# Layer-0 FFN: the gate's high-part rounding moved from VectorE to ScalarE under a new semaphore, and early MoE routing placed ahead of the last two attention projections

A Trainium2 kernel in raw Bass, reviewed for correctness before it was run.

## The reference

~~~python
import numpy as np
import jax
import jax.numpy as jnp
def _softmax(x, axis=-1):
    return jax.nn.softmax(x, axis=axis)
def _gelu(x):
    return jax.nn.gelu(x, approximate=True)
def _silu(x):
    return jax.nn.silu(x)
def _sigmoid(x):
    return jax.nn.sigmoid(x)
def _layernorm(x, axis=-1, eps=1e-05):
    m = jnp.mean(x, axis=axis, keepdims=True)
    v = jnp.var(x, axis=axis, keepdims=True)
    return (x - m) / jnp.sqrt(v + eps)
def _scatter_add(tgt, idx, src, axis=0):
    return tgt.at[idx].add(src)
def _segment_sum(src, seg, n):
    return jax.ops.segment_sum(src, seg, n)
kernel_name = 'mk_xattn_ffn_d2_seqx_r4_53aaa3'
def setup_inputs(seed: int=0):
    np.random.seed(seed)
    _w = jnp.asarray
    def _rec_inputs():
        import jax
        import jax.numpy as jnp
        _rk = jax.random.key(seed)
        x = 7.22e-05 + 1 * jax.random.normal(jax.random.fold_in(_rk, 1), (4, 512, 256), jnp.float32)
        _lenS = 512 - jax.random.randint(jax.random.fold_in(_rk, 7), (4,), 0, max(1, 512 // 4) + 1, jnp.int32)
        _lenS2 = 64 - jax.random.randint(jax.random.fold_in(_rk, 8), (4,), 0, max(1, 64 // 4) + 1, jnp.int32)
        _ctx_1024P = jax.random.normal(jax.random.fold_in(_rk, 11), (4, 16, 256), jnp.float32)
        _ctx_1024c = jax.random.dirichlet(jax.random.fold_in(_rk, 511), 0.3 * jnp.ones((16,), jnp.float32), (4, 64))
        _ctx_1024t = jnp.einsum('bsk,bkd->bsd', _ctx_1024c, _ctx_1024P)
        _ctx_1024t = _ctx_1024t * jax.lax.rsqrt(jnp.mean(jnp.square(_ctx_1024t)) + 1e-12) * 0.953939
        ctx_1024 = -1.39393e-06 + 0.999914 * (_ctx_1024t + 0.3 * jax.random.normal(jax.random.fold_in(_rk, 611), (4, 64, 256), jnp.float32))
        _validS = jnp.arange(512)[None, :] < _lenS[:, None]
        _validS2 = jnp.arange(64)[None, :] < _lenS2[:, None]
        _causal = jnp.tril(jnp.ones((512, 512), dtype=bool))
        mask_1x1xSxS2_ik1 = jnp.where(jnp.broadcast_to(_validS2[0:1, None, None, :], (1, 1, 512, 64)), 1, 0).astype(jnp.int32)
        return (x, ctx_1024, mask_1x1xSxS2_ik1)
    x, ctx_1024, mask_1x1xSxS2_ik1 = _rec_inputs()
    def _L0_xattn_setup():
        import jax, jax.numpy as jnp
        import numpy as np
        EPS = 1e-05
        def layernorm(x, g, b):
            mu = jnp.mean(x, axis=-1, keepdims=True)
            var = jnp.var(x, axis=-1, keepdims=True)
            return (x - mu) * jax.lax.rsqrt(var + EPS) * g + b
        DIM = 256
        CTX = 256
        HEADS = 12
        DHEAD = 64
        INNER = HEADS * DHEAD
        B = 4
        F = 512
        J = 256
        key = jax.random.key(seed)
        ks = jax.random.split(key, 8)
        s = lambda d: 1.0 / np.sqrt(d)
        return {'x': jax.random.normal(ks[0], (B, F, DIM), jnp.float32), 'tab_x': jax.random.normal(ks[1], (B, J, CTX), jnp.float32), 'tab_g': jnp.ones((CTX,), jnp.float32), 'tab_b': jnp.zeros((CTX,), jnp.float32), 'vid_g': jnp.ones((DIM,), jnp.float32), 'vid_b': jnp.zeros((DIM,), jnp.float32), 'Wq': jax.random.normal(ks[2], (DIM, INNER), jnp.float32) * s(DIM), 'Wk': jax.random.normal(ks[3], (CTX, INNER), jnp.float32) * s(CTX), 'Wv': jax.random.normal(ks[4], (CTX, INNER), jnp.float32) * s(CTX), 'q_g': jnp.ones((INNER,), jnp.float32), 'q_b': jnp.zeros((INNER,), jnp.float32), 'k_g': jnp.ones((INNER,), jnp.float32), 'k_b': jnp.zeros((INNER,), jnp.float32), 'Wo': jax.random.normal(ks[5], (INNER, DIM), jnp.float32) * s(INNER), 'bo': jnp.zeros((DIM,), jnp.float32)}
    _L0_xattn_all = _L0_xattn_setup()
    _L0_xattn_in = {k: v for k, v in _L0_xattn_all.items() if k in ('tab_g', 'tab_b', 'vid_g', 'vid_b', 'Wq', 'Wk', 'Wv', 'q_g', 'q_b', 'k_g', 'k_b', 'Wo', 'bo')}
    del _L0_xattn_all
    def _L0_ffn_setup():
        import jax, jax.numpy as jnp
        import numpy as np
        D_IN, D_HID = (256, 1024)
        def _ternary(key, shape):
            return jax.random.randint(key, shape, -1, 2).astype(jnp.float32)
        def _tlin(x, w, s):
            return jnp.einsum('bsi,oi->bso', x, w) * s
        key = jax.random.key(seed)
        ks = jax.random.split(key, 12)
        inv = lambda fan: 1.0 / np.sqrt(fan).astype(np.float32)
        return {'x': jax.random.normal(ks[0], (4, 512, D_IN), dtype=jnp.float32), 'w1_w': _ternary(ks[1], (D_HID, D_IN)), 'w1_s': jax.random.uniform(ks[2], (D_HID,), dtype=jnp.float32) * inv(D_IN), 'w2_w': _ternary(ks[3], (D_HID, D_IN)), 'w2_s': jax.random.uniform(ks[4], (D_HID,), dtype=jnp.float32) * inv(D_IN), 'h1_w': _ternary(ks[5], (D_HID, D_HID)), 'h1_s': jax.random.uniform(ks[6], (D_HID,), dtype=jnp.float32) * inv(D_HID), 'h2_w': _ternary(ks[7], (D_HID, D_HID)), 'h2_s': jax.random.uniform(ks[8], (D_HID,), dtype=jnp.float32) * inv(D_HID), 'w3_w': _ternary(ks[9], (D_IN, D_HID)), 'w3_s': jax.random.uniform(ks[10], (D_IN,), dtype=jnp.float32) * inv(D_HID)}
    _L0_ffn_all = _L0_ffn_setup()
    _L0_ffn_in = {k: v for k, v in _L0_ffn_all.items() if k in ('w1_w', 'w1_s', 'w2_w', 'w2_s', 'h1_w', 'h1_s', 'h2_w', 'h2_s', 'w3_w', 'w3_s')}
    del _L0_ffn_all
    def _L1_xattn_setup():
        import jax, jax.numpy as jnp
        import numpy as np
        D_MODEL = 256
        NUM_HEADS = 16
        D_K = D_MODEL // NUM_HEADS
        B, S = (4, 512)
        key = jax.random.key(seed)
        ks = jax.random.split(key, 12)
        std = 1.0 / np.sqrt(D_MODEL)
        mk = lambda k: jax.random.normal(k, (D_MODEL, D_MODEL), jnp.float32) * std
        return {'q': jax.random.normal(ks[0], (B, S, D_MODEL), jnp.float32), 'k': jax.random.normal(ks[1], (B, S, D_MODEL), jnp.float32), 'v': jax.random.normal(ks[2], (B, S, D_MODEL), jnp.float32), 'mask': jax.random.randint(ks[3], (1, 1, S, S), 0, 2, jnp.int32), 'Wq': mk(ks[4]), 'bq': jnp.zeros((D_MODEL,), jnp.float32), 'Wk': mk(ks[5]), 'bk': jnp.zeros((D_MODEL,), jnp.float32), 'Wv': mk(ks[6]), 'bv': jnp.zeros((D_MODEL,), jnp.float32), 'Wo': mk(ks[7]), 'bo': jnp.zeros((D_MODEL,), jnp.float32)}
    _L1_xattn_all = _L1_xattn_setup()
    _L1_xattn_in = {k: v for k, v in _L1_xattn_all.items() if k in ('Wq', 'bq', 'Wk', 'bk', 'Wv', 'bv', 'Wo', 'bo')}
    del _L1_xattn_all
    def _L1_ffn_setup():
        import jax, jax.numpy as jnp
        import numpy as np
        D = 256
        N_EXP = 8
        TOP_K = 1
        key = jax.random.key(seed)
        ks = jax.random.split(key, 7)
        s = 0.02
        return {'x': jax.random.normal(ks[0], (4, 512, D), jnp.float32), 'gate_w': jax.random.normal(ks[1], (D, N_EXP), jnp.float32) * s, 'gate_b': jnp.zeros((N_EXP,), jnp.float32), 'w1': jax.random.normal(ks[2], (N_EXP, D, 4 * D), jnp.float32) * s, 'b1': jnp.zeros((N_EXP, 4 * D), jnp.float32), 'w2': jax.random.normal(ks[3], (N_EXP, 4 * D, D), jnp.float32) * s, 'b2': jnp.zeros((N_EXP, D), jnp.float32)}
    _L1_ffn_all = _L1_ffn_setup()
    _L1_ffn_in = {k: v for k, v in _L1_ffn_all.items() if k in ('gate_w', 'gate_b', 'w1', 'b1', 'w2', 'b2')}
    del _L1_ffn_all
    return {'x': x, 'ctx_1024': ctx_1024, 'mask_1x1xSxS2_ik1': mask_1x1xSxS2_ik1, 'L0_xattn_tab_g': _L0_xattn_in['tab_g'], 'L0_xattn_tab_b': _L0_xattn_in['tab_b'], 'L0_xattn_vid_g': _L0_xattn_in['vid_g'], 'L0_xattn_vid_b': _L0_xattn_in['vid_b'], 'L0_xattn_Wq': _L0_xattn_in['Wq'], 'L0_xattn_Wk': _L0_xattn_in['Wk'], 'L0_xattn_Wv': _L0_xattn_in['Wv'], 'L0_xattn_q_g': _L0_xattn_in['q_g'], 'L0_xattn_q_b': _L0_xattn_in['q_b'], 'L0_xattn_k_g': _L0_xattn_in['k_g'], 'L0_xattn_k_b': _L0_xattn_in['k_b'], 'L0_xattn_Wo': _L0_xattn_in['Wo'], 'L0_xattn_bo': _L0_xattn_in['bo'], 'L0_ffn_w1_w': _L0_ffn_in['w1_w'], 'L0_ffn_w1_s': _L0_ffn_in['w1_s'], 'L0_ffn_w2_w': _L0_ffn_in['w2_w'], 'L0_ffn_w2_s': _L0_ffn_in['w2_s'], 'L0_ffn_h1_w': _L0_ffn_in['h1_w'], 'L0_ffn_h1_s': _L0_ffn_in['h1_s'], 'L0_ffn_h2_w': _L0_ffn_in['h2_w'], 'L0_ffn_h2_s': _L0_ffn_in['h2_s'], 'L0_ffn_w3_w': _L0_ffn_in['w3_w'], 'L0_ffn_w3_s': _L0_ffn_in['w3_s'], 'L1_xattn_Wq': _L1_xattn_in['Wq'], 'L1_xattn_bq': _L1_xattn_in['bq'], 'L1_xattn_Wk': _L1_xattn_in['Wk'], 'L1_xattn_bk': _L1_xattn_in['bk'], 'L1_xattn_Wv': _L1_xattn_in['Wv'], 'L1_xattn_bv': _L1_xattn_in['bv'], 'L1_xattn_Wo': _L1_xattn_in['Wo'], 'L1_xattn_bo': _L1_xattn_in['bo'], 'L1_ffn_gate_w': _L1_ffn_in['gate_w'], 'L1_ffn_gate_b': _L1_ffn_in['gate_b'], 'L1_ffn_w1': _L1_ffn_in['w1'], 'L1_ffn_b1': _L1_ffn_in['b1'], 'L1_ffn_w2': _L1_ffn_in['w2'], 'L1_ffn_b2': _L1_ffn_in['b2']}
def reference(x, ctx_1024, mask_1x1xSxS2_ik1, L0_xattn_tab_g, L0_xattn_tab_b, L0_xattn_vid_g, L0_xattn_vid_b, L0_xattn_Wq, L0_xattn_Wk, L0_xattn_Wv, L0_xattn_q_g, L0_xattn_q_b, L0_xattn_k_g, L0_xattn_k_b, L0_xattn_Wo, L0_xattn_bo, L0_ffn_w1_w, L0_ffn_w1_s, L0_ffn_w2_w, L0_ffn_w2_s, L0_ffn_h1_w, L0_ffn_h1_s, L0_ffn_h2_w, L0_ffn_h2_s, L0_ffn_w3_w, L0_ffn_w3_s, L1_xattn_Wq, L1_xattn_bq, L1_xattn_Wk, L1_xattn_bk, L1_xattn_Wv, L1_xattn_bv, L1_xattn_Wo, L1_xattn_bo, L1_ffn_gate_w, L1_ffn_gate_b, L1_ffn_w1, L1_ffn_b1, L1_ffn_w2, L1_ffn_b2):
    import jax
    import jax.numpy as jnp
    def _L0_xattn_ref(x, tab_x, tab_g, tab_b, vid_g, vid_b, Wq, Wk, Wv, q_g, q_b, k_g, k_b, Wo, bo):
        import jax, jax.numpy as jnp
        import numpy as np
        EPS = 1e-05
        def layernorm(x, g, b):
            mu = jnp.mean(x, axis=-1, keepdims=True)
            var = jnp.var(x, axis=-1, keepdims=True)
            return (x - mu) * jax.lax.rsqrt(var + EPS) * g + b
        DIM = 256
        CTX = 256
        HEADS = 12
        DHEAD = 64
        INNER = HEADS * DHEAD
        B = 4
        F = 512
        J = 256
        scale = DHEAD ** (-0.5)
        kv_in = layernorm(tab_x, tab_g, tab_b)
        q = layernorm(layernorm(x, vid_g, vid_b) @ Wq, q_g, q_b)
        k = layernorm(kv_in @ Wk, k_g, k_b)
        v = kv_in @ Wv
        split = lambda t: t.reshape(t.shape[0], t.shape[1], HEADS, DHEAD).transpose(0, 2, 1, 3)
        q, k, v = (split(q) * scale, split(k), split(v))
        sim = jnp.einsum('bhid,bhjd->bhij', q, k)
        attn = jax.nn.softmax(sim, axis=-1)
        out = jnp.einsum('bhij,bhjd->bhid', attn, v)
        out = out.transpose(0, 2, 1, 3).reshape(x.shape[0], x.shape[1], INNER)
        return out @ Wo + bo
    def _L0_ffn_ref(x, w1_w, w1_s, w2_w, w2_s, h1_w, h1_s, h2_w, h2_s, w3_w, w3_s):
        import jax, jax.numpy as jnp
        import numpy as np
        D_IN, D_HID = (256, 1024)
        def _ternary(key, shape):
            return jax.random.randint(key, shape, -1, 2).astype(jnp.float32)
        def _tlin(x, w, s):
            return jnp.einsum('bsi,oi->bso', x, w) * s
        h = jax.nn.silu(_tlin(x, w1_w, w1_s)) * _tlin(x, w2_w, w2_s)
        h = jax.nn.gelu(_tlin(h, h1_w, h1_s), approximate=False)
        h = jax.nn.gelu(_tlin(h, h2_w, h2_s), approximate=False)
        return _tlin(h, w3_w, w3_s)
    def _L1_xattn_ref(q, k, v, mask, Wq, bq, Wk, bk, Wv, bv, Wo, bo):
        import jax, jax.numpy as jnp
        import numpy as np
        D_MODEL = 256
        NUM_HEADS = 16
        D_K = D_MODEL // NUM_HEADS
        B, S = (4, 512)
        N = q.shape[0]
        def proj(x, W, b):
            y = x @ W.T + b
            return y.reshape(N, -1, NUM_HEADS, D_K).transpose(0, 2, 1, 3)
        qh, kh, vh = (proj(q, Wq, bq), proj(k, Wk, bk), proj(v, Wv, bv))
        scores = jnp.einsum('bhqd,bhkd->bhqk', qh, kh) / jnp.sqrt(jnp.float32(D_K))
        scores = jnp.where(mask == 0, jnp.float32(-1000000000.0), scores)
        attn = jax.nn.softmax(scores, axis=-1)
        x = jnp.einsum('bhqk,bhkd->bhqd', attn, vh)
        x = x.transpose(0, 2, 1, 3).reshape(N, -1, NUM_HEADS * D_K)
        return x @ Wo.T + bo
    def _L1_ffn_ref(x, gate_w, gate_b, w1, b1, w2, b2):
        import jax, jax.numpy as jnp
        import numpy as np
        D = 256
        N_EXP = 8
        TOP_K = 1
        b, s, d = x.shape
        xf = x.reshape(-1, d)
        logits = xf @ gate_w + gate_b
        pb = jax.nn.softmax(logits, axis=-1)
        _, idx = jax.lax.top_k(pb, TOP_K)
        sel = jnp.any(idx[:, :, None] == jnp.arange(N_EXP)[None, None, :], axis=1)
        weights = pb * sel
        def expert_step(acc, params):
            w1e, b1e, w2e, b2e, wgt = params
            h = jax.nn.gelu(xf @ w1e + b1e, approximate=False)
            y = h @ w2e + b2e
            return (acc + wgt[:, None] * y, None)
        out0 = jnp.zeros_like(xf)
        out, _ = jax.lax.scan(expert_step, out0, (w1, b1, w2, b2, weights.T))
        return out.reshape(b, s, d)
    x = x + _L0_xattn_ref(_layernorm(x, axis=-1), ctx_1024, L0_xattn_tab_g, L0_xattn_tab_b, L0_xattn_vid_g, L0_xattn_vid_b, L0_xattn_Wq, L0_xattn_Wk, L0_xattn_Wv, L0_xattn_q_g, L0_xattn_q_b, L0_xattn_k_g, L0_xattn_k_b, L0_xattn_Wo, L0_xattn_bo)
    x = x + _L0_ffn_ref(_layernorm(x, axis=-1), L0_ffn_w1_w, L0_ffn_w1_s, L0_ffn_w2_w, L0_ffn_w2_s, L0_ffn_h1_w, L0_ffn_h1_s, L0_ffn_h2_w, L0_ffn_h2_s, L0_ffn_w3_w, L0_ffn_w3_s)
    x = x + _L1_xattn_ref(_layernorm(x, axis=-1), ctx_1024, ctx_1024, mask_1x1xSxS2_ik1, L1_xattn_Wq, L1_xattn_bq, L1_xattn_Wk, L1_xattn_bk, L1_xattn_Wv, L1_xattn_bv, L1_xattn_Wo, L1_xattn_bo)
    x = x + _L1_ffn_ref(_layernorm(x, axis=-1), L1_ffn_gate_w, L1_ffn_gate_b, L1_ffn_w1, L1_ffn_b1, L1_ffn_w2, L1_ffn_b2)
    return x
_drawn_inputs = setup_inputs
def setup_inputs(seed=0):
    import zlib
    import numpy as np
    out = dict(_drawn_inputs(seed))
    spreads = {'L0_xattn_tab_g': (1.0, 0.2),
     'L0_xattn_tab_b': (0.0, 0.1),
     'L0_xattn_vid_g': (1.0, 0.2),
     'L0_xattn_vid_b': (0.0, 0.1),
     'L0_xattn_q_g': (1.0, 0.2),
     'L0_xattn_q_b': (0.0, 0.1),
     'L0_xattn_k_g': (1.0, 0.2),
     'L0_xattn_k_b': (0.0, 0.1),
     'L0_xattn_bo': (0.0, 0.1),
     'L1_xattn_bq': (0.0, 0.1),
     'L1_xattn_bk': (0.0, 0.1),
     'L1_xattn_bv': (0.0, 0.1),
     'L1_xattn_bo': (0.0, 0.1),
     'L1_ffn_gate_b': (0.0, 0.1),
     'L1_ffn_b1': (0.0, 0.1),
     'L1_ffn_b2': (0.0, 0.1)}
    factors = {}
    for name, (base, spread) in spreads.items():
        noise = np.random.default_rng([zlib.crc32(name.encode()), seed]).standard_normal(out[name].shape)
        drawn = base * np.exp(spread * noise) if base else spread * noise
        out[name] = jnp.asarray(drawn.astype(out[name].dtype))
    for name, factor in factors.items():
        out[name] = (out[name] * factor).astype(out[name].dtype)
    return out
~~~

## The kernel before

This version passed the check below.

Parts that the change does not touch are left out, as marked.

~~~python
from contextlib import ExitStack
import numpy as np
import concourse.bass as bass
from concourse import mybir
F32 = mybir.dt.float32
F32R = mybir.dt.float32r
BF16 = mybir.dt.bfloat16
I32 = mybir.dt.int32
U32 = mybir.dt.uint32
ALU = mybir.AluOpType
ACT = mybir.ActivationFunctionType
AX = mybir.AxisListType
P = 128
B, S, D = 4, 512, 256
KEYS = 64
ROWS = B * KEYS
TT = S // P
NT = B * TT
KD = D // P
H0, DH0 = 12, 64
INNER = H0 * DH0
PAIRS = H0 // 2
HALF = INNER // 2
HP = H0 // 2
# ... lines 25 to 29 left out
HID = 1024
KH = HID // P
E = 8
TURN = 4
HS = P // 2
MT = NT + E // 2
FIRST = (B - 1) * TT
EARLY = -(-(FIRST * P - E * (P - 1)) // P)
LATER = MT - EARLY
EH, LH = 2 * EARLY, 2 * LATER
FULL = (2 * (NT - EARLY) - E) // 2 + 1 if (2 * (NT - EARLY) - E) % 2 else (2 * (NT - EARLY) - E) // 2
ORDER = [n for pair in zip(range(FULL), range(FULL, LATER - 1)) for n in pair] + [LATER - 1]
HALVES = [1] * EARLY + [2 if FULL <= _n < LATER - 1 else 1 for _n in ORDER]
WHOLE = set(range(EARLY)) | {EARLY + t for t, _n in enumerate(ORDER) if _n < FULL}
FIRST_LOAD = [sum(HALVES[:t]) for t in range(MT + 1)]
SLOT_OF = [t for t in range(MT) for _ in range(HALVES[t])]
LOADS = len(SLOT_OF) - EARLY
LOAD_RING = 6
PAIRED = [t for t in range(MT) if HALVES[t] == 2]
EXP_COLS = KD * HID + KH
EPS = 1e-5
MASKED = 2.0 ** 100
DE = D + E
PAD = 32
COLS, NCOLS = {}, 0
# ... lines 55 to 59 left out
ROW_AT, NROWS = {}, 0
# ... lines 61 to 63 left out
CONST_AT, NCONST = {}, 0
# ... lines 65 to 68 left out
F_HID = 3 * KH
RING = 6
NOBODY = 2.0 * NT * P
BITS = 2 * HID
def after(eng, sem, turn, per_turn, n):
    eng.wait_ge(sem, turn * per_turn + (n + 1))
class Order:
    def __init__(self, eng, sem, turn=None, per_turn=0):
        self.eng, self.sem, self.turn, self.per_turn, self.n = eng, sem, turn, per_turn, 0
    def mark(self, ins):
        ins.then_inc(self.sem, 1)
        self.n += 1
    def join(self):
        if self.turn is None:
            self.eng.wait_ge(self.sem, self.n)
        else:
            after(self.eng, self.sem, self.turn, self.per_turn, self.n)
# ... lines 86 to 90 left out
def build(nc, x, ctxt, mask, cols_d, rows_d, const_d, wk0_d, wv0_d, wq0_d, wo0_d, wk1_d, wv1_d, wq1_d, wo1_d,
          fw1_d, fw2_d, fh1_d, fh2_d, fw3_d, gate_w_d, wo1n_d, ew1_d, ew2_d, eb2_d, eb1_d, rows_d2, ffn_copy, out):
    top = ExitStack()
    with top:
# ... lines 95 to 97 left out
        def sem(name):
            return top.enter_context(nc.semaphore(name))
# ... lines 100 to 240 left out
        ps = top.enter_context(nc.psum_tensor("ps", [P, 8, 512], F32))
# ... lines 242 to 317 left out
        def normalise(pool, dst, batch, done, done_turn, per_turn, first, src=x_res):
# ... lines 319 to 321 left out
            pool.tensor_tensor(dst, src[:, bass.ts(batch, TT), :], wide(mean_all[:, bass.ts(batch, TT)]),
                               ALU.subtract).then_inc(done, 1)
            after(pool, done, done_turn, per_turn, first + 1)
            pool.nop(nofuse=True)
# ... lines 326 to 338 left out
        LAST = B - 1
        UNIT_BANKS = (1, 6, 7)
        M_BANKS = ((2, 7), (3, 4))
        PER_BANK = 2
        VT_UNITS = PAIRS // PER_BANK
        VW_UNITS = PAIRS // PER_BANK
        ACT_UNITS = VT_UNITS + B * VW_UNITS + 1
# ... lines 346 to 684 left out
        def attn0_scalar(act):
# ... lines 686 to 703 left out
            def probabilities(b, first):
                for g in range(first, first + 2):
                    act.wait_ge(a_pT_full, PAIRS * b + g + 1)
                    if g == 0 and b:
                        act.wait_ge(a_o_full, TT * b)
                    nc.scalar.activation(a_pT[:, g, :], ps[:, g % 2, :], ACT.Identity).then_inc(a_pT_out, 1)
            def unit(u, dst):
                act.wait_ge(p_unit, u + 1)
# ... lines 712 to 724 left out
            for k in range(KD):
                src = ps[:, 2, k * ROWS:(k + 1) * ROWS]
                nc.scalar.activation(cT[:, k, :], src, ACT.Identity).then_inc(p_ct, 2)
                for half in range(2):
                    nc.scalar.activation(cT2[:, k, :, half, :], src.rearrange("p (b s) -> p b s", b=B), ACT.Identity)\
                        .then_inc(p_ct, 1)
            rows_in(0)
            act.wait_ge(p_gram, 2)
            nc.scalar.activation(gram[:].rearrange("p k n -> p (k n)"), ps[:, 3, :], ACT.Identity).then_inc(p_g_out, 1)
            columns(0)
            act.wait_ge(p_cols, 3)
# ... lines 736 to 740 left out
            for g in range(PAIRS):
                act.wait_ge(p_m_full, g + 1)
                nc.scalar.activation(m_all[:, :, :, 2 * g * KEYS:(2 * g + 1) * KEYS],
                                     ps[:, M_BANKS[g % 2][0], :].rearrange("p (c b k) -> p b c k", c=KD, b=B),
                                     ACT.Identity).then_inc(p_even, 1)
            for i in range(PAIRS // 2):
                act.wait_ge(p_c_full, i + 1)
# ... lines 748 to 781 left out
            for j in range(TT):
# ... lines 783 to 787 left out
                nc.scalar.activation(a_pT[:, TT:PAIRS, tokens],
                                     ps[:, 2 * (j % 2) + 1, 0:(PAIRS - TT) * P].rearrange("p (g n) -> p g n", n=P),
                                     ACT.Identity).then_inc(a_pT_out, 1)
        def attn0_vector(dve):
            order = Order(dve, p_dve)
# ... lines 793 to 920 left out
            query_var(1)
            steps = bit_steps(Order(dve, f_check_own[0]), 0, (fh1, fw1, fw2))
            for b in range(1, LAST):
                subtract_max(b, 0)
# ... lines 925 to 970 left out
        def keep_moments(pool, turn, norm):
            pool.nop(nofuse=True)
            nc.gpsimd.tensor_tensor(rstd_all[:, bass.ts(turn, TT)], var_eps[:, 0:TT], con("minus_half", TT),
                                    ALU.pow).then_inc(norm, 1)
            pool.tensor_copy(mean_all[:, bass.ts(turn, TT)], mean_var[:, 0:TT, 0]).then_inc(norm, 1)
        def ring_bank(n):
            return 2 + n % RING
        def ring_free(pe, turn, n):
            n -= RING
            if n < 0:
                if n >= -TT:
                    after(pe, f_y_taken, turn, TT, n + TT)
            elif n < 2 * KH:
                after(pe, *((f_up_taken, turn, KH) if n % 2 else (f_act_out, turn, F_HID)), n // 2 + 1)
            else:
                after(pe, f_act_out, turn, F_HID, KH + n - 2 * KH + 1)
        F_MM = 4 * KH + TT
        RANKS_EARLY, RANKS_LAST, RANKS_AT, POOL_LOGITS = 5, 1, 2 * P, 7
        LATE = 2
        scalar_out, g_own, g_end, hot_ready, placed, consts_ready, route_full, rows_last, scalar_in, tensor_in = (
            sem(n) for n in ("scalar_out", "g_own", "g_end", "hot_ready", "placed", "consts_ready", "route_full",
                             "rows_last", "scalar_in", "tensor_in"))
        c_z, c_x_full, c_x_out, c_q_full, c_q_out, c_s_full, c_sub, c_exp, c_inv, c_prob, c_pT_full, c_pT_out, \
            c_pv_full, c_pv_out, c_wo_full, c_wo_taken, c_keys, c_values, c_bo, c_var, c_norm, c_shift, c_xn, c_s_own = (sem("c_" + n) for n in (
                "z", "x_full", "x_out", "q_full", "q_out", "s_full", "sub", "exp", "inv", "prob", "pT_full", "pT_out",
                "pv_full", "pv_out", "wo_full", "wo_taken", "keys", "values", "bo", "var", "norm", "shift", "xn",
                "s_own"))
        ld_fold, gate_full, fold_out, g_part_full, g_part_out, gate_ready, g_pool_own = (
            sem(n) for n in ("ld_fold", "gate_full", "fold_out", "g_part_full", "g_part_out", "gate_ready",
                             "g_pool_own"))
        def first_or(buffers, b):
            return buffers[0] if b == 0 else buffers[1 + b % (len(buffers) - 1)]
        def ffn_columns(pe, b, bank):
            after(pe, f_in, b, 2, 2)
            after(pe, f_x_lo, b, KD, 0)
            for k in range(KD):
                for j in range(TT):
                    ins = nc.tensor.transpose(ps[:, bank + k, j * P:(j + 1) * P], x_in[:, j, k * P:(k + 1) * P], ident)
                ins.then_inc(f_tp_full, 1)
        def ffn_split(dve, b, bank):
            for k in range(KD):
                after(dve, f_tp_full, b, KD, k + 1)
                nc.vector.tensor_copy(f_xT[0][:, k, :], ps[:, bank + k, :]).then_inc(f_x_hi, 1)
                after(dve, f_x_hi, b, KD, k + 1)
                nc.vector.tensor_tensor(f_xT[1][:, k, :], ps[:, bank + k, :], f_xT[0][:, k, :].bitcast(F32),
                                        ALU.subtract).then_inc(f_x_lo, 1)
        def ffn_sync(sp):
            sp.wait_ge(a_o_full, NT)
            sp.wait_ge(f_bits_or, 1)
            sp.dma_start(fh2[:], ffn_copy[4]).then_inc(ld_h2, 16)
        def ffn_gpsimd(pool):
            for i in range(B):
                after(pool, f_tp_full, i, KD, KD)
                normalise(pool, x_in[:], (i + 1) % B, f_in, i + 1, 2, 0)
                if i == LAST:
                    attn1_keys(pool, 0)
                    attn1_keys(pool, 1)
                after(pool, f_var, i, TT, TT)
                keep_moments(pool, i, f_norm)
                tiles = slice(i * TT, (i + 1) * TT)
                after(pool, f_norm, i, 2, 2)
                pool.tensor_tensor(shift_in[:, tiles], mean_all[:, tiles], rstd_all[:, tiles], ALU.mult)\
                    .then_inc(shift_own, 1)
# ... lines 1034 to 1036 left out
        def ffn_tensor(pe):
# ... lines 1038 to 1047 left out
            def step(one_pass, out, w, x, w_at, x_at, k, swap):
                for part in range(2):
                    wk = w[:, k, w_at].bitcast(F32R) if one_pass else w[:, k, w_at]
                    xk = x[part][:, k, x_at]
                    xk = xk if one_pass else xk.bitcast(F32)
                    ins = nc.tensor.matmul(out, *((xk, wk) if swap else (wk, xk)),
                                           start=(k == 0 and part == 0),
                                           stop=(k == w.shape[1] - 1 and part == 1))
                return ins
            def two_products(exact, outs, w, x, w_ats, x_ats, signal, ready, swap=False):
# ... lines 1058 to 1076 left out
            for i in range(B):
                after(pe, f_x_lo, i, KD, KD)
                for o in range(KH):
                    for n, w in ((2 * o, fw1), (2 * o + 1, fw2)):
# ... lines 1081 to 1083 left out
                        product(first, ps[:, ring_bank(n), :], w, f_xT, slice(o * P, (o + 1) * P),
                                slice(0, S), f_mm_full)
                for at_, w, src in ((2 * KH, fh1, f_ha), (3 * KH, fh2, f_hb)):
                    if w is fh2 and i == 0:
                        all_partitions_bits(pe, 1, 0)
                        pe.wait_ge(f_checked, 2)
                        second = pe.value_load(inexact[0:1, 1:2])
                    flag = first if w is fh1 else second
                    parts = [slice(o * P, (o + 1) * P) for o in range(KH)]
                    ring_free(pe, i, at_)
                    ring_free(pe, i, at_ + 1)
                    two_products(flag, [ps[:, ring_bank(at_ + o), :] for o in range(2)], w, src, parts[0:2],
                                 [slice(0, S)] * 2, f_mm_full,
                                 lambda k: after(pe, f_split, i, F_HID, at_ - 2 * KH + k + 1))
                    for o in range(2, KH):
                        ring_free(pe, i, at_ + o)
                        product(flag, ps[:, ring_bank(at_ + o), :], w, src, parts[o], slice(0, S), f_mm_full)
                        if w is fh2 and i == LAST and o == 3:
                            after(pe, f_in, B, 2, 2)
                            attn1_columns(pe, 0)
                        if w is fh2 and i == LAST and o == 5:
                            attn1_queries(pe, 0)
                if i + 1 < B:
                    ffn_columns(pe, i + 1, 0)
                tokens = [slice(j * P, (j + 1) * P) for j in range(TT)]
                ring_free(pe, i, 4 * KH)
                ring_free(pe, i, 4 * KH + 1)
                two_products(second, [ps[:, ring_bank(4 * KH + j), 0:D] for j in range(2)], fw3, f_ha,
                             [slice(0, D)] * 2, tokens[0:2], f_mm_full,
                             lambda k: after(pe, f_split, i, F_HID, 2 * KH + k + 1), swap=True)
                for j in range(2, TT):
                    ring_free(pe, i, 4 * KH + j)
                    product(second, ps[:, ring_bank(4 * KH + j), 0:D], fw3, f_ha, slice(0, D), tokens[j],
                            f_mm_full, swap=True)
        def ffn_scalar(act):
            for i in range(B):
                for m in range(F_HID):
                    o = m % KH
                    n = 2 * o if m < KH else m + KH
                    after(act, f_mm_full, i, F_MM, n + 1)
                    after(act, f_split, i, F_HID, max(m - 2, 0))
                    nc.scalar.activation(f_raw[:, m % 3, :], ps[:, ring_bank(n), :],
                                         ACT.Silu if m < KH else ACT.Gelu,
                                         scale=col(("w1_s", "h1_s", "h2_s")[m // KH], o)).then_inc(f_act_out, 1)
                    if i == LAST and m == 2 * KH + 3:
                        attn1_columns_out(act, 0)
                    if i == LAST and m == 2 * KH + 5:
                        attn1_queries_out(act, 0)
        def ffn_vector(dve):
            for i in range(B):
                order = Order(dve, f_dve, i, F_HID + 3 * TT)
                for m in range(F_HID):
                    o = m % KH
                    raw = f_raw[:, m % 3, :]
                    if m < KH:
                        after(dve, f_mm_full, i, F_MM, 2 * o + 2)
                        after(dve, f_act_out, i, F_HID, m + 1)
                        nc.vector.scalar_tensor_tensor(raw, ps[:, ring_bank(2 * o + 1), :], col("w2_s", o), raw,
                                                       ALU.mult, ALU.mult).then_inc(f_up_taken, 1)
                        after(dve, f_up_taken, i, KH, o + 1)
                    else:
                        after(dve, f_act_out, i, F_HID, m + 1)
                    hi, lo = (part[:, o, :] for part in (f_hb if m // KH == 1 else f_ha))
                    order.step(nc.vector.tensor_copy(hi, raw))
                    nc.vector.tensor_tensor(lo, raw, hi.bitcast(F32), ALU.subtract).then_inc(f_split, 1)
                    if m == KH - 1 and i == 0:
                        dve.wait_ge(ld_h2, 16)
                        for _ in bit_steps(Order(dve, f_check_own[1]), 1, (fh2, fw3)):
                            pass
                    if m == 2 * KH - 1 and i == 0:
                        take_bits(dve, 1, 0)
                if i + 1 < B:
                    ffn_split(dve, i + 1, 0)
                for j in range(TT):
                    after(dve, f_mm_full, i, F_MM, 4 * KH + j + 1)
                    x_tile = x_res[:, i * TT + j, :]
                    nc.vector.tensor_tensor(f_tmp[:, j % 2, :], ps[:, ring_bank(4 * KH + j), 0:D], row("s3"), ALU.mult)\
                        .then_inc(f_y_taken, 1)
                    after(dve, f_y_taken, i, TT, TT - 1 + j + 1)
                    if j == 0:
                        after(dve, f_norm, i, 2, 0)
                    order.step(nc.vector.tensor_tensor(x_tile, x_tile, f_tmp[:, j % 2, :], ALU.add))
                    moments(order, j, [x_tile])
                    add_eps(j).then_inc(f_var, 1)
                order.end()
        def attn1_columns(pe, b):
            if b:
                pe.wait_ge(c_z, TT * b)
            for k in range(KD):
                if b and k == 1:
                    pe.wait_ge(g_part_out, b)
                for j in range(TT):
                    ins = nc.tensor.transpose(ps[:, k, j * P:(j + 1) * P], x_in[:, j, k * P:(k + 1) * P], ident)
                ins.then_inc(c_x_full, 1)
        def gate_part(pe, b):
# ... lines 1179 to 1186 left out
        def gate_part_out(act, b):
            act.wait_ge(g_part_full, b + 1)
            nc.scalar.activation(gate_x[b][:], ps[:, 1, 0:P], ACT.Identity).then_inc(g_part_out, 1)
        def attn1_queries(pe, b):
            pe.wait_ge(c_x_out, KD * (b + 1))
# ... lines 1192 to 1196 left out
        def attn1_columns_out(act, b):
            for k in range(KD):
                act.wait_ge(c_x_full, KD * b + k + 1)
                nc.scalar.activation(first_or(c_xT, b)[:, k, :], ps[:, k, :], ACT.Identity).then_inc(c_x_out, 1)
        def attn1_queries_out(act, b):
            for o in range(NG1):
                act.wait_ge(c_q_full, NG1 * b + o + 1)
                nc.scalar.activation(first_or(c_qT, b)[:, o, :], ps[:, o, :], ACT.Identity, scale=DH1 ** -0.5,
                                     bias=scaled[:, 2 * PAIRS + o:2 * PAIRS + o + 1]).then_inc(c_q_out, 1)
        def b2_loads(t):
# ... lines 1207 to 1209 left out
        def expert_of(n):
            return e_expert[0:1, n:n + 1] if n < EARLY else expert[0:1, n - EARLY:n - EARLY + 1]
        def gather(pool, t):
            u = t % TURN
            if t >= TURN:
                pool.wait_ge(e_y_out, t - TURN + 1)
            found = rows_d2[0:FIRST * P, :] if t < EARLY else rows_d2
            pool.indirect_dma_start(xs[:, u, :], None, found,
                                    bass.IndirectOffsetOnAxis(ap=token_in[:, t:t + 1], axis=0))\
                .then_inc(e_gathered[u], 16)
        def attn1_sync(sp):
# ... lines 1221 to 1238 left out
            for t in range(MT):
# ... lines 1240 to 1257 left out
                if t >= TURN:
                    sp.wait_ge(e_sum, t - TURN + 1)
                else:
                    sp.wait_ge(rows_stored, 16 * 2 * LAST)
                if t in PAIRED:
# ... lines 1263 to 1267 left out
                for h, e in enumerate(experts):
                    part = half_rows(h) if t not in WHOLE else slice(0, P)
                    sp.dma_start(eb2[part, u, :], eb2_d[bass.ts(e, 1), :].broadcast_to([part.stop - part.start, D]))\
                        .then_inc(e_b2[u], 16)
# ... lines 1272 to 1367 left out
        def attn1_tensor(pe):
# ... lines 1369 to 1389 left out
            def probabilities(b, first, n):
                if first == 0:
                    pe.wait_ge(c_prob, TT * (b + 1))
                    if b + 2 < B:
                        pe.wait_ge(c_q_out, NG1 * (b + 3))
                    else:
                        pe.wait_ge(g_part_out, B)
                for m in range(first, first + n):
# ... lines 1398 to 1404 left out
            def heads(b):
                pe.wait_ge(c_values, NG1 * (b + 1))
                pe.wait_ge(c_pT_out, PAIRS1 * (b + 1))
                for o in range(NG1):
# ... lines 1409 to 1412 left out
                    ins.then_inc(c_pv_full, 1)
            def project(b, j):
                n = b * TT + j
                if j == 0:
# ... lines 1417 to 1425 left out
            def fold():
# ... lines 1427 to 1432 left out
                for i in range(2):
                    for k in range(KD):
                        ins = nc.tensor.matmul(ps[:, 6, (2 + i) * PAD:(2 + i) * PAD + E],
                                               bo1_wide[:, k, :] if i else con("ones", P), gate_w[:, k, 0:E],
                                               start=(k == 0), stop=(k == KD - 1))
                ins.then_inc(gate_full, 1)
# ... lines 1439 to 1473 left out
            for b in range(B):
# ... lines 1475 to 1479 left out
                if b >= 2:
                    project(b - 2, 0)
                    project(b - 2, 1)
                if b < LAST:
                    attn1_queries(pe, b + 1)
                scores(b, 2)
                if b >= 1:
                    probabilities(b - 1, 0, 2)
                scores(b, 3)
                if b == 0:
                    fold()
                if b >= 1:
                    probabilities(b - 1, 2, 2)
                if b >= 2:
                    project(b - 2, 2)
                if b >= 1:
                    probabilities(b - 1, 4, 2)
                if b >= 2:
                    project(b - 2, 3)
                if b >= 1:
                    probabilities(b - 1, 6, 2)
                    heads(b - 1)
            gate_parts()
            for j in range(TT):
                project(B - 2, j)
            probabilities(LAST, 0, 8)
            pe.wait_ge(consts_ready, 8)
            early_ranks()
            heads(LAST)
            project(LAST, 0)
            project(LAST, 1)
            project(LAST, 2)
            project(LAST, 3)
            pe.wait_ge(scalar_out, 1)
            pe.wait_ge(tensor_in, 1)
            slot_products(ps[:, 1, 160:160 + 2 * EARLY], slice(0, FIRST), e_hi_hot, slice(1, 3), EARLY)
            pe.wait_ge(placed, 2)
            last_ranks()
        def attn1_scalar(act):
            def exponential(b, j):
                act.wait_ge(c_sub, TT * b + j + 1)
                nc.scalar.activation(c_tok[b % 2][:, j], c_tok[b % 2][:, j], ACT.Exp).then_inc(c_exp, 1)
            def rows_in(b):
                act.wait_ge(shift_ready, b + 1)
                act.wait_ge(c_x_full, KD * b)
                for j in range(TT):
                    t = b * TT + j
                    nc.scalar.activation(x_in[:, j, :], x_res[:, t, :], ACT.Identity, scale=rstd_all[:, t:t + 1],
                                         bias=shift_in[:, t:t + 1]).then_inc(c_z, 1)
            def rows_out(b, first=0, n=TT):
                act.wait_ge(c_shift, 2 * (b + 1))
                for t in range(b * TT + first, b * TT + first + n):
                    nc.scalar.activation(xn_e[:, t, :], x_res[:, t, :], ACT.Identity, scale=rstd[:, t:t + 1],
                                         bias=shift_out[:, t:t + 1]).then_inc(c_xn, 1)
            def probabilities(b, first, n):
                for m in range(first, first + n):
                    act.wait_ge(c_pT_full, PAIRS1 * b + m + 1)
                    if m == 0 and b:
                        act.wait_ge(c_pv_full, NG1 * b)
                    nc.scalar.activation(c_pT[:, m, :], ps[:, m % 2, :], ACT.Identity)\
                        .then_inc(c_pT_out, 1)
            def heads(b):
                for o in range(NG1):
                    act.wait_ge(c_pv_full, NG1 * b + o + 1)
                    nc.scalar.activation(c_oT[:, o, :], ps[:, o, :], ACT.Identity).then_inc(c_pv_out, 1)
            def fold_results():
                act.wait_ge(gate_full, 1)
                parts = ps[:, 6, 0:4 * PAD].rearrange("p (m e) -> p m e", e=PAD)
                nc.scalar.activation(wo1[:, :, D:DE], parts[:, 0:KD, 0:E], ACT.Identity).then_inc(fold_out, 1)
                nc.scalar.activation(gate_fixed[:], parts[:, KD:KD + 2, 0:E], ACT.Identity).then_inc(fold_out, 1)
            rows_in(1)
            for b in range(B):
# ... lines 1552 to 1577 left out
            act.wait_ge(scalar_in, 1)
            nc.scalar.activation(e_hi_hot[:, :, 1, :], e_hi_hot[:, :, 0, :], ACT.Identity, scale=con("place", 1))\
                .then_inc(scalar_out, 1)
            rows_out(LAST)
# ... lines 1582 to 1597 left out
        def attn1_vector(dve):
            s_order = Order(dve, c_s_own)
            g_order = Order(dve, g_own)
            def subtract_max(b, j):
                dve.wait_ge(c_s_full, TT * b + j + 1)
# ... lines 1603 to 1607 left out
                nc.vector.tensor_tensor(c_tok[b % 2][:, j], logits, top_.unsqueeze(2).broadcast_to([P, H1, KEYS]),
                                        ALU.subtract).then_inc(c_sub, 1)
            def invert_sum(b, j):
                dve.wait_ge(c_exp, TT * b + j + 1)
# ... lines 1612 to 1729 left out
            def places(bank, first, n):
# ... lines 1731 to 1733 left out
                g_order.step(nc.vector.scalar_tensor_tensor(g_who[:, slots], g_places[:, 1, slots], float(P),
                                                            g_places[:, 0, slots], ALU.mult, ALU.add))
            def early_tokens():
                dve.wait_ge(route_full, 2)
                places(ps[:, 1, 160:160 + 2 * EARLY], 0, EARLY)
# ... lines 1739 to 1743 left out
            def last_counts():
# ... lines 1745 to 1747 left out
                g_order.step(nc.vector.tensor_scalar(g_halves[0][:], g_count[:], 6, None, ALU.logical_shift_right))
                g_order.step(nc.vector.tensor_tensor(g_halves[1][:], g_halves[0][:], e_taken[:], ALU.subtract))
                g_order.mark(nc.vector.tensor_scalar(g_first_i[:, 0, E:2 * E], g_halves[1][:], 126, None,
                                                     ALU.bitwise_and))
# ... lines 1752 to 1756 left out
                g_order.mark(nc.vector.scalar_tensor_tensor(
                    g_vals[:, 1, E - 1:2 * E - 1], g_vals[:, 4, E - 1:2 * E - 1], g_vals[:, 3, 2 * E - 1:2 * E],
                    g_vals[:, 3, E:2 * E], ALU.add, ALU.subtract))
                g_order.step(nc.vector.tensor_tensor(g_vals[:, 2, E - 1:2 * E - 1], g_vals[:, 3, E - 1:2 * E - 1],
                                                     e_taken[:], ALU.subtract))
                token_rank(g_order, slice(FIRST, NT), ps[:, RANKS_LAST, RANKS_AT:RANKS_AT + TT * E])
            def last_places():
# ... lines 1764 to 1795 left out
            def weight_parts():
# ... lines 1797 to 1799 left out
                g_order.step(nc.vector.tensor_copy(g_part[0][:], g_rest[0][:]))
                g_order.step(nc.vector.tensor_tensor(g_rest[1][:], g_rest[0][:], g_part[0][:], ALU.subtract))
                g_order.step(nc.vector.tensor_copy(g_part[1][:], g_rest[1][:]))
                g_order.step(nc.vector.tensor_tensor(g_part[2][:], g_rest[1][:], g_part[1][:], ALU.subtract))
            def weight_rows(dst, hot, tiles, n):
                for i in range(3):
# ... lines 1806 to 1826 left out
                    half = slice(g * 4 * P, (g + 1) * 4 * P)
                    nc.vector.tensor_tensor(h_raw[:, half], ps[:, 2 + 2 * (t % 2) + g, :], b1_rows[:, half], ALU.add)\
                        .then_inc(e_raw, 1)
            def second_weights(i):
                n = FIRST_LOAD[PAIRED[i]] + 1
                e = dve.value_load(expert_of(n), min_val=0, max_val=E - 1)
                if i >= 2:
                    dve.wait_ge(e_down_full, PAIRED[i - 2] + 1)
                nc.vector.tensor_copy(ew2_b[:, i % 2].rearrange("p k n -> p (k n)"),
                                      ew2[:, bass.ts(e, 1)].rearrange("p a k n -> p (a k n)")).then_inc(e_w2, 1)
            def sums(t):
                u = t % TURN
                part = slice(0, P) if t in WHOLE else slice(0, HS * HALVES[t])
                dve.wait_ge(e_down_full, t + 1)
                dve.wait_ge(e_b2[u], 16 * b2_loads(t))
                if t >= TURN:
                    dve.wait_ge(e_stored[u], 16 * (t // TURN))
                nc.vector.tensor_tensor(ys[part, u, :], ps[part, 6 + t % 2, 0:D], eb2[part, u, :], ALU.add)\
                    .then_inc(e_sum, 1)
                dve.wait_ge(e_sum, t + 1)
                dve.wait_ge(e_gathered[u], 16 * (t // TURN + 1))
                nc.vector.scalar_tensor_tensor(ys[part, u, :], ys[part, u, :], weight[part, t:t + 1],
                                               xs[part, u, D:2 * D], ALU.mult, ALU.add).then_inc(e_y_out, 1)
            dve.wait_ge(g_pool_own, POOL_LOGITS)
            choose(g_order, slice(0, 2 * TT))
            logits(2)
            choose(g_order, slice(2 * TT, FIRST))
            early_places()
            residual(LAST, 0)
            residual(LAST, 1)
            residual(LAST, 2)
            residual(LAST, 3)
            early_tokens()
            logits(LAST)
            choose(g_order, slice(FIRST, NT))
            nc.vector.tensor_tensor(g_ex[:], g_e[:], spread(g_max[:], E), ALU.subtract).then_inc(scalar_in, 1)
            columns(0)
            weight_parts()
            weight_rows(e_w_hot, e_hi_hot, slice(0, FIRST), EH)
            last_counts()
            columns(1)
            last_places()
            dve.wait_ge(route_full, 4)
            weights(ps[:, 7, 0:3 * EARLY], 0, EARLY)
            columns(2)
            dve.wait_ge(placed, 3)
            dve.wait_ge(rows_last, 32)
            sums(0)
            last_experts()
            last_tokens()
            weight_rows(g_w_hot, g_hi_hot, slice(0, NT), LH)
            columns(3)
            sums(1)
            dve.wait_ge(route_full, 6)
            weights(ps[:, 1, 64:64 + 3 * LATER], EARLY, LATER)
            dve.wait_ge(placed, 7)
            dve.wait_ge(ld_ew, 16)
            for t in range(2, MT):
                if t + 1 in PAIRED:
                    add_b1(t + 1)
                if t + 2 < MT:
                    columns(t + 2)
                if t + 2 in PAIRED:
                    second_weights(PAIRED.index(t + 2))
                sums(t)
        def moe_gpsimd(pool):
            def scatter(t):
                u = t % TURN
                pool.wait_ge(e_y_out, t + 1)
                to = token_in if t < EARLY else token
                pool.indirect_dma_start(out_rows, bass.IndirectOffsetOnAxis(ap=to[:, t:t + 1], axis=0),
                                        ys[:, u, :], None, bounds_check=NT * P - 1, oob_is_err=False)\
# ... lines 1899 to 1909 left out
        def moe_tensor(pe):
# ... lines 1911 to 1918 left out
            def up(t):
# ... lines 1920 to 1923 left out
                for g in range(2):
# ... lines 1925 to 1927 left out
                    if t in PAIRED:
                        for k in range(KD):
                            at_ = k * HID + g * 4 * P
                            for h, n in enumerate(loads):
                                ins = nc.tensor.matmul(bank[half_rows(h), :], xsT[:, t % 2, k, half_rows(h)],
                                                       ew1[n % LOAD_RING][:, at_:at_ + 4 * P],
                                                       start=(k == 0), stop=(k == KD - 1))
                    else:
                        part = slice(0, P) if t in WHOLE else half_rows(0)
                        for q in range(4):
                            for k in range(KD):
                                at_ = k * HID + (4 * g + q) * P
                                ins = nc.tensor.matmul(bank[:, q * P + part.start:q * P + part.stop],
                                                       ew1[loads[0] % LOAD_RING][:, at_:at_ + P],
                                                       xsT[:, t % 2, k, part], start=(k == 0), stop=(k == KD - 1))
                    ins.then_inc(e_up_full, 1)
            def turn(t):
# ... lines 1945 to 1951 left out
            def down(t):
# ... lines 1953 to 1960 left out
                for k in range(KH):
                    if k % 4 == 0:
                        pe.wait_ge(e_h, 2 * t + k // 4 + 1)
                    part = slice(0, P) if t in WHOLE else half_rows(0)
                    ins = nc.tensor.matmul(ps[part, 6 + t % 2, 0:D], hT[:, t % 2, k, part],
                                           ew2[:, bass.ts(e, 1), k, :].rearrange("p a n -> p (a n)"),
                                           start=(k == 0), stop=(k == KH - 1))
# ... lines 1968 to 1997 left out
        def moe_scalar(act):
            act.wait_ge(scalar_in, 2)
            nc.scalar.activation(g_ex[:], g_ex[:], ACT.Exp).then_inc(scalar_out, 1)
            for t in range(MT):
# ... lines 2002 to 2007 left out
                if t in PAIRED:
# ... lines 2009 to 2013 left out
                    for g in range(2):
                        act.wait_ge(e_turned, 2 * i + g + 1)
                        nc.scalar.activation(hT[:, t % 2, 4 * g:4 * g + 4, :].rearrange("p k n -> p (k n)"),
                                             ps[:, 2 + 2 * (t % 2) + g, :], ACT.Identity).then_inc(e_h, 1)
                    continue
                n = FIRST_LOAD[t]
# ... lines 2020 to 2083 left out
def kernel(**inputs):
# ... lines 2085 to 2112 left out
    args = [nc.dram_tensor(k, v.shape, mybir.dt.from_np(v.dtype), kind="ExternalInput").ap()
            for k, v in arrays.items()]
    scratch = [nc.dram_tensor(k, shape, F32, kind="Internal").ap()
               for k, shape in (("rows", (NT * P, 2 * D)),)]
    out = nc.dram_tensor("out_0", (B, S, D), F32, kind="ExternalOutput").ap()
    ffn_copy = [nc.dram_tensor(k + "_copy", arrays["in_" + k].shape, F32, kind="Internal").ap()
# ... lines 2119 to 2122 left out
~~~

## The change

In the gated stage of the layer-0 FFN, VectorE made the gate product, its rounded high part and the low remainder. The change moves the rounded copy to ScalarE, one step behind the activations, so that VectorE keeps only the product and the subtraction; a new semaphore `f_hi` links the two engines. In layer 1, the early slot products on TensorE and `early_tokens` on VectorE run before the last two projections and residuals, so that the first expert gathers can start sooner.

~~~diff
--- before.py
+++ after.py
@@ -997,8 +997,9 @@
                 "s_own"))
         ld_fold, gate_full, fold_out, g_part_full, g_part_out, gate_ready, g_pool_own = (
             sem(n) for n in ("ld_fold", "gate_full", "fold_out", "g_part_full", "g_part_out", "gate_ready",
                              "g_pool_own"))
+        f_hi = sem("f_hi")
         def first_or(buffers, b):
             return buffers[0] if b == 0 else buffers[1 + b % (len(buffers) - 1)]
         def ffn_columns(pe, b, bank):
             after(pe, f_in, b, 2, 2)
@@ -1114,39 +1115,53 @@
                 for j in range(2, TT):
                     ring_free(pe, i, 4 * KH + j)
                     product(second, ps[:, ring_bank(4 * KH + j), 0:D], fw3, f_ha, slice(0, D), tokens[j],
                             f_mm_full, swap=True)
+        def gated_high(act, i, o):
+            after(act, f_up_taken, i, KH, o + 1)
+            nc.scalar.activation(f_ha[0][:, o, :], f_raw[:, o % 3, :], ACT.Identity).then_inc(f_hi, 1)
         def ffn_scalar(act):
             for i in range(B):
                 for m in range(F_HID):
                     o = m % KH
                     n = 2 * o if m < KH else m + KH
+                    if m == KH:
+                        gated_high(act, i, KH - 1)
                     after(act, f_mm_full, i, F_MM, n + 1)
                     after(act, f_split, i, F_HID, max(m - 2, 0))
                     nc.scalar.activation(f_raw[:, m % 3, :], ps[:, ring_bank(n), :],
                                          ACT.Silu if m < KH else ACT.Gelu,
                                          scale=col(("w1_s", "h1_s", "h2_s")[m // KH], o)).then_inc(f_act_out, 1)
+                    if 0 < m < KH:
+                        gated_high(act, i, m - 1)
                     if i == LAST and m == 2 * KH + 3:
                         attn1_columns_out(act, 0)
                     if i == LAST and m == 2 * KH + 5:
                         attn1_queries_out(act, 0)
         def ffn_vector(dve):
             for i in range(B):
-                order = Order(dve, f_dve, i, F_HID + 3 * TT)
+                order = Order(dve, f_dve, i, F_HID - KH + 3 * TT)
+                def gated_low(o):
+                    after(dve, f_hi, i, KH, o + 1)
+                    nc.vector.tensor_tensor(f_ha[1][:, o, :], f_raw[:, o % 3, :], f_ha[0][:, o, :].bitcast(F32),
+                                            ALU.subtract).then_inc(f_split, 1)
                 for m in range(F_HID):
                     o = m % KH
                     raw = f_raw[:, m % 3, :]
                     if m < KH:
                         after(dve, f_mm_full, i, F_MM, 2 * o + 2)
                         after(dve, f_act_out, i, F_HID, m + 1)
                         nc.vector.scalar_tensor_tensor(raw, ps[:, ring_bank(2 * o + 1), :], col("w2_s", o), raw,
                                                        ALU.mult, ALU.mult).then_inc(f_up_taken, 1)
-                        after(dve, f_up_taken, i, KH, o + 1)
+                        if o:
+                            gated_low(o - 1)
+                        if o == KH - 1:
+                            gated_low(o)
                     else:
                         after(dve, f_act_out, i, F_HID, m + 1)
-                    hi, lo = (part[:, o, :] for part in (f_hb if m // KH == 1 else f_ha))
-                    order.step(nc.vector.tensor_copy(hi, raw))
-                    nc.vector.tensor_tensor(lo, raw, hi.bitcast(F32), ALU.subtract).then_inc(f_split, 1)
+                        hi, lo = (part[:, o, :] for part in (f_hb if m // KH == 1 else f_ha))
+                        order.step(nc.vector.tensor_copy(hi, raw))
+                        nc.vector.tensor_tensor(lo, raw, hi.bitcast(F32), ALU.subtract).then_inc(f_split, 1)
                     if m == KH - 1 and i == 0:
                         dve.wait_ge(ld_h2, 16)
                         for _ in bit_steps(Order(dve, f_check_own[1]), 1, (fh2, fw3)):
                             pass
@@ -1507,13 +1522,13 @@
             early_ranks()
             heads(LAST)
             project(LAST, 0)
             project(LAST, 1)
-            project(LAST, 2)
-            project(LAST, 3)
             pe.wait_ge(scalar_out, 1)
             pe.wait_ge(tensor_in, 1)
             slot_products(ps[:, 1, 160:160 + 2 * EARLY], slice(0, FIRST), e_hi_hot, slice(1, 3), EARLY)
+            project(LAST, 2)
+            project(LAST, 3)
             pe.wait_ge(placed, 2)
             last_ranks()
         def attn1_scalar(act):
             def exponential(b, j):
@@ -1853,11 +1868,11 @@
             choose(g_order, slice(2 * TT, FIRST))
             early_places()
             residual(LAST, 0)
             residual(LAST, 1)
+            early_tokens()
             residual(LAST, 2)
             residual(LAST, 3)
-            early_tokens()
             logits(LAST)
             choose(g_order, slice(FIRST, NT))
             nc.vector.tensor_tensor(g_ex[:], g_e[:], spread(g_max[:], E), ALU.subtract).then_inc(scalar_in, 1)
             columns(0)
~~~

## The check

The check is the build for the chip, then a run in the instruction-level simulator with its race detector on. The run must end, and the outputs must be finite and agree with the reference within bounds. The ways it can end:

A. it passes
B. a data race: two accesses to the same memory (SBUF, PSUM or DRAM) that nothing orders, a PSUM bank conflict among them
C. a semaphore race: a wait that different increments can meet, or an increment or clear that is not ordered with a wait and can change what the wait sees
D. deadlock or hang: instructions wait on each other for ever, whether the build finds the cycle, the simulator stops, or the run times out
E. NaN or inf turns up in an output or on the way
F. wrong values: finite, but they differ from the reference by more than the check allows
G. a read of memory that was never written or still holds another tile's data, or an access out of bounds
H. the build refuses the kernel: no space, an operand or instruction that the hardware rules do not allow, or a check of the builder such as low-precision accumulation
I. the chip stops the program with an error

## The review, before the run

**Semaphore base (least trusted).** `after` waits for `turn * per_turn + (n + 1)`, one more than `n`. Its callers pass the number of increments already needed:
- ScalarE waits `after(act, f_mm_full, i, F_MM, n + 1)` for product `n`, counted from 0.
- - VectorE's last wait of the FFN on `f_mm_full` is `after(dve, f_mm_full, i, F_MM, 4 * KH + j + 1)`. At `i=3, j=3` it asks for 3·36+36+1 = 145.
- There are `F_MM` = 36 products a turn, so 144 real increments in all.
- `after(pe, f_x_lo, b, KD, 0)` likewise asks for 1 at `b=0`, before any split has run.

The earlier version passes, so these semaphores must start at 1, set in lines not shown. `f_y_taken` must start at `TT`, as `TT - 1 + j + 1` shows.

The new `f_hi = sem("f_hi")` is plain. `sem` only enters `nc.semaphore(name)`, and no changed line adds a starting increment. Its only increment is in `gated_high`, once per `o`.

Turn 0 with `f_hi` starting at 0:
- `gated_low(o)` waits for `f_hi >= o + 2`, which is the high part of `o+1`.
- For `o` = 0 to 5 this is merely late. `gated_high(o+1)` follows activation `o+2`, which needs only `f_split` for `o-1`.
- `gated_low(6)` needs 8. That comes from `gated_high(act, i, KH - 1)` at `m == KH`, which needs only the product from VectorE, issued earlier.
- `gated_low(7)` needs 9, but turn 0 gives only 8.
- ScalarE then waits at `m = 8` for an `fh1` product. TensorE's `two_products` waits for the eighth `f_split`, and `gated_low(7)` is what gives it.

VectorE, TensorE and ScalarE then wait on each other for ever. The version is safe only if hidden code gives every semaphore a start of 1 generically. That is unlikely, because `p_dve` and the `c_` semaphores are waited on from zero.

**If `f_hi` did start at 1:**
- `f_raw` has three slots. Activation `m` waits for `m-2` splits, so `gated_low(m-3)` is done, and through `f_hi` so is `gated_high(m-3)`. Safe.
- The product written into `raw` is ordered to ScalarE by `after(act, f_up_taken, i, KH, o + 1)`. It is ordered to the VectorE subtraction through `f_hi`. Dropping the direct wait is safe.
- `f_ha[0]` now has two writers. ScalarE's write in turn `i` follows `f_up_taken`, raised by VectorE after it waited for all of turn `i-1`'s `fw3` products. VectorE's rewrite at `m >= 2*KH` follows an `fh2` product, issued after `fh1` has read `f_ha`. Safe.
- TensorE reads both halves after `f_split`, which implies `f_hi`. Safe.
- `f_split` still gets `KH + 2*KH = F_HID` increments a turn.
- `f_dve` loses `KH` steps and its per-turn count becomes `F_HID - KH + 3 * TT`. Consistent.
- The interleaving of activation `m` with `gated_high(m-1)` makes no cycle with the six-bank ring.

**Routing reorder.** `early_places` still precedes the residuals on VectorE, so its release of `scalar_in` does not appear to depend on projections 2 and 3. `slot_products` comes after `heads(LAST)` and two projections; projections 0 and 1 should already require the copies out of banks 0 and 1. TensorE may now write projections 2 and 3 while VectorE reads bank 1, which is safe if projections use other banks; the body of `project` is not shown. The producer of `tensor_in` is hidden too, a small further deadlock risk.

**Numerics and build.** The low part is still raw minus the stored high part, so the pair adds up to the raw value. An Identity activation writing an operand matches the style used elsewhere. No new buffers; one more semaphore against the 256 on the core, of which some are reserved.

Chances: A 0.19, B 0.05, C 0.02, D 0.68, E 0.01, F 0.02, G 0.01, H 0.02, I 0.00.

Forecast: D

## The result

The version deadlocked.

~~~text
DeadlockException: Deadlock detected!
simulate(): machine quiescent with 29 timeline(s) still parked — deadlock:
  core 0 I-10040: parked on SemWait { wait: SyncWait { sync_type: semaphore, id: 255, ant_name: Some("f_hi"), wait_mode: sem_ge_imm, wait_value: Some(9), wait_reg: None }, receive_overhead_ns: 7 }
  core 0 I-10042: parked on DeviceAcquire { device: Engine { engine: DVE, component: WAIT_STAGE }, role: OTHER, parts: DeviceParts { mask: 65535, mode: 0 } }
  core 0 I-10044: parked on DeviceAcquire { device: Engine { engine: DVE, component: WAIT_STAGE }, role: OTHER, parts: DeviceParts { mask: 65535, mode: 0 } }
  core 0 I-10046: parked on DeviceAcquire { device: Engine { engine: DVE, component: WAIT_STAGE }, role: OTHER, parts: DeviceParts { mask: 65535, mode: 0 } }
  core 0 I-10048: parked on DeviceAcquire { device: Engine { engine: DVE, component: WAIT_STAGE }, role: OTHER, parts: DeviceParts { mask: 65535, mode: 0 } }
  core 0 I-10050: parked on DeviceAcquire { device: Engine { engine: DVE, component: WAIT_STAGE }, role: OTHER, parts: DeviceParts { mask: 65535, mode: 0 } }
  core 0 I-10052: parked on DeviceAcquire { device: Engine { engine: DVE, component: WAIT_STAGE }, role: OTHER, parts: DeviceParts { mask: 65535, mode: 0 } }
  core 0 I-10054: parked on DeviceAcquire { device: Engine { engine: DVE, component: WAIT_STAGE }, role: OTHER, parts: DeviceParts { mask: 65535, mode: 0 } }
  core 0 I-10056: parked on DeviceAcquire { device: Engine { engine: DVE, component: WAIT_STAGE }, role: OTHER, parts: DeviceParts { mask: 65535, mode: 0 } }
  core 0 I-10064: parked on DeviceAcquire { device: Engine { engine: DVE, component: ISSUE_QUEUE }, role: OTHER, parts: DeviceParts { mask: 65535, mode: 0 } }
  core 0 I-1029: parked on SemWait { wait: SyncWait { sync_type: semaphore, id: 125, ant_name: Some("f_var"), wait_mode: sem_ge_imm, wait_value: Some(5), wait_reg: None }, receive_overhead_ns: 8 }
  core 0 I-2245: parked on DeviceAcquire { device: Engine { engine: PE, component: WAIT_STAGE }, role: OTHER, parts: DeviceParts { mask: 65535, mode: 0 } }
  core 0 I-2245: parked on SemWait { wait: SyncWait { sync_type: semaphore, id: 123, ant_name: Some("f_split"), wait_mode: sem_ge_imm, wait_value: Some(9), wait_reg: None }, receive_overhead_ns: 29 }
  core 0 I-2246: parked on DeviceAcquire { device: Engine { engine: PE, component: WAIT_STAGE }, role: OTHER, parts: DeviceParts { mask: 65535, mode: 0 } }
  core 0 I-2247: parked on DeviceAcquire { device: Engine { engine: PE, component: W
~~~

## The repair

A later version passed the same check. Against the failing version:

~~~diff
--- before.py
+++ after.py
@@ -1135,19 +1135,19 @@
                         gated_high(act, i, m - 1)
                     if i == LAST and m == 2 * KH + 3:
                         attn1_columns_out(act, 0)
                     if i == LAST and m == 2 * KH + 5:
                         attn1_queries_out(act, 0)
         def ffn_vector(dve):
             for i in range(B):
                 order = Order(dve, f_dve, i, F_HID - KH + 3 * TT)
                 def gated_low(o):
-                    after(dve, f_hi, i, KH, o + 1)
+                    dve.wait_ge(f_hi, i * KH + o + 1)
                     nc.vector.tensor_tensor(f_ha[1][:, o, :], f_raw[:, o % 3, :], f_ha[0][:, o, :].bitcast(F32),
                                             ALU.subtract).then_inc(f_split, 1)
                 for m in range(F_HID):
                     o = m % KH
                     raw = f_raw[:, m % 3, :]
                     if m < KH:
                         after(dve, f_mm_full, i, F_MM, 2 * o + 2)
                         after(dve, f_act_out, i, F_HID, m + 1)
                         nc.vector.scalar_tensor_tensor(raw, ps[:, ring_bank(2 * o + 1), :], col("w2_s", o), raw,
~~~

## Why

`gated_low` waits for one increment too many on the new semaphore. `after` waits for `turn * per_turn + (n + 1)`. Its printed callers, those on `f_y_taken` apart, pass the number of increments already needed, which is right for a semaphore that starts at 1; on one that starts at 0 such a call asks for one too many. Code that passed shows such a start: the last FFN wait on `f_mm_full` asks for 3·36 + 36 + 1 = 145, while four turns of `F_MM` = 36 products give 144. The lines that supply the start are left out.

`f_hi = sem("f_hi")` has no such start in the change. Its only increment is the one in `gated_high`, eight per turn. `gated_low` nevertheless says `after(dve, f_hi, i, KH, o + 1)`.

In turn 0 the wait for `o` is therefore `o + 2`. Only `i = 0`, `o = 7` gives 9, the value the tool prints for the parked `f_hi` wait. The wait of `gated_low(6)`, for 8, comes earlier on VectorE in the same trip `m = 7`, so it had passed and `f_hi` was at 8.

The order of events:
- **VectorE**, trip 7: the product, then `gated_low(6)`, then `gated_low(7)`, which parks on 9. Its `f_split` increment is never issued.
- **ScalarE**: activation 7, `gated_high(6)`, then at `m == KH` the call `gated_high(act, i, KH - 1)`, the eighth and last increment of turn 0. Next it needs `f_mm_full` for product `n = 16`. The ninth increment would be `gated_high` for `o = 0` in turn 1, behind all 24 activations of turn 0.
- **TensorE**: product 16 belongs to `two_products` on `fh1`. Its wait for `k = 7` is `f_split` at 8 + 1 = 9, the wait printed for I-2245. `f_split` starts at 1 and has seven increments, so it holds 8.
- **GpSimd**: the printed wait on `f_var` for 5 equals `after(pool, f_var, i, TT, TT)` at `i = 0`. VectorE raises `f_var` only at the end of the turn, so this is a consequence.

VectorE thus waits for a later ScalarE instruction, ScalarE for TensorE, and TensorE for VectorE's next subtraction. For `o` = 0 to 6 the same error only delays VectorE by one high part.

The repair replaces one line with `dve.wait_ge(f_hi, i * KH + o + 1)`. That number is reached exactly when `gated_high` for turn `i` and column `o` has completed, since ScalarE alone raises `f_hi`, in order. This cures the deadlock, and the subtraction still waits for the high part it reads. It removes no needed ordering.

The `f_dve` count of `F_HID - KH + 3 * TT`, the two-engine writing of `f_ha[0]` and the moved `early_tokens` and `slot_products` are unchanged in the later version that passed. They are not the cause. Giving `f_hi` one starting increment would also fit the old wait; not run.

The printed list breaks off before any ScalarE wait, so that link comes from the code. How the other semaphores get their start is not shown.

## On a chip

The fault would hang a chip too: within turn 0 no reachable instruction raises `f_hi` to 9, so the wait can never be met, whatever the timing. This rests on the code's own counts and on the Trainium skill's page "Debugging Trainium Hangs", which lists unsatisfiable semaphore waits among the causes of kernel hangs; no chip run is shown.

## The review in hindsight

The review was right, both in the letter and in the place. The deciding step was to read `after` itself and test it against calls in the passing version: 145 asked of `f_mm_full` against 144 increments showed that such semaphores start at 1. It then set the plain `f_hi = sem("f_hi")` beside that.

"`gated_low(7)` needs 9, but turn 0 gives only 8" is the tool's printed value. The cycle through the eighth `f_split` is the one the TensorE wait confirms. It also separated the late waits from the fatal one, by showing that the next high part does not depend on the waiting subtraction for `o` up to 6.

Its conditional section, on what would hold if `f_hi` started at 1, checked the slot reuse of `f_raw` and the two writers of `f_ha[0]`. The later pass, with those lines unchanged, agrees with it.

## What to carry to other kernels

When a new semaphore is waited on through an existing helper, put numbers into the helper and compare the last wait of a turn with the increments issued up to then. With a hidden `+ 1` in the helper, a caller that passes the number of increments needed is right for a semaphore that starts at 1; for one that starts at 0 it has to pass one less. An off-by-one wait in a pipelined loop can pass every trip but the last of a turn, because the next trip's increment covers it. So test the trip where the producer needs the consumer's result before it can signal again.
